# A change to a kernel

A Trainium2 kernel in Tile for eight cores. Each change is traced through the code before it is run; then its result is given, and at the end why.

## The inputs

From the reference program:

~~~python
kernel_name = 'mk_conv_preact_d2_conv_nchw64_r2_4a0ae2'
~~~

The reference program's inputs, by name, type and shape, before any split over the cores:

~~~text
x: bfloat16 [16, 32, 112, 112]
L1_conv_gn1_w: bfloat16 [32]
L1_conv_gn1_b: bfloat16 [32]
L1_conv_conv1_w: bfloat16 [32, 33, 3, 3]
L1_conv_conv1_b: bfloat16 [32]
L1_conv_gn2_w: bfloat16 [32]
L1_conv_gn2_b: bfloat16 [32]
L1_conv_conv2_w: bfloat16 [32, 33, 3, 3]
L1_conv_conv2_b: bfloat16 [32]
L1_conv_gn3_w: bfloat16 [32]
L1_conv_gn3_b: bfloat16 [32]
~~~

## The kernel

This version passes the check below.

~~~python
import numpy as np
import ml_dtypes
from concourse import mybir
import concourse.bass as bass
from concourse.replica_groups import get_dma_mask_from_physical
from concourse.libnrt import logical_to_physical_core_id, PhysicalAddress
F32 = mybir.dt.float32
BF = mybir.dt.bfloat16
ALU = mybir.AluOpType
AF = mybir.ActivationFunctionType
EPS = 1e-5
STEPS = 6
DT = 1.0 / STEPS
ORDER = ((1, 2, 3, 4, 5, 6, 0), (0, 1, 2, 3, 4, 5, 6))
N_ACT = 3
N_DVE = 7 - N_ACT
BIAS = 6.0
NPIX = 112 * 112
EB = 8
class Plan:
    def __init__(self):
        self.ops = []
        self.last_write = {}
        self.readers = {}
    def op(self, eng, dur, fn, r=(), w=(), after=0.0, bias=0.0):
        n = len(self.ops)
        deps = set()
        for k in r:
            if k in self.last_write:
                deps.add(self.last_write[k])
        for k in w:
            if k in self.last_write:
                deps.add(self.last_write[k])
            deps.update(self.readers.get(k, ()))
        deps.discard(n)
        for k in r:
            self.readers.setdefault(k, []).append(n)
        for k in w:
            self.last_write[k] = n
            self.readers[k] = []
        self.ops.append((eng, dur, fn, sorted(deps), after, bias))
    @staticmethod
    def hop(a, b):
        if a == b:
            return 0.0 if a == "PE" else 0.063
        if a == "PE":
            return 0.3
        if b == "PE":
            return 0.25
        return 0.14
    def order(self):
        n = len(self.ops)
        succ = [[] for _ in range(n)]
        for i, o in enumerate(self.ops):
            for d in o[3]:
                succ[d].append(i)
        rank = [0.0] * n
        for i in range(n - 1, -1, -1):
            e, dur, _, _, after, _ = self.ops[i]
            tail = max((self.hop(e, self.ops[j][0]) + after + rank[j] for j in succ[i]), default=0.0)
            rank[i] = dur + tail
        prio = [rank[i] + self.ops[i][5] for i in range(n)]
        need = [len(o[3]) for o in self.ops]
        ready = {}
        at = [0.0] * n
        for i in range(n):
            if need[i] == 0:
                ready.setdefault(self.ops[i][0], []).append(i)
        free = {}
        start = [0.0] * n
        left = n
        while left:
            best = None
            for e, lst in ready.items():
                if not lst:
                    continue
                t = max(free.get(e, 0.0), min(at[i] for i in lst))
                if best is None or t < best[0]:
                    best = (t, e)
            t, e = best
            cand = [i for i in ready[e] if at[i] <= t + 1e-9]
            i = max(cand, key=lambda j: prio[j])
            ready[e].remove(i)
            start[i] = t
            _, dur, _, _, after, _ = self.ops[i]
            free[e] = t + dur
            left -= 1
            for j in succ[i]:
                at[j] = max(at[j], t + dur + after + self.hop(e, self.ops[j][0]))
                need[j] -= 1
                if need[j] == 0:
                    ready.setdefault(self.ops[j][0], []).append(j)
        seq = sorted(range(n), key=lambda i: (start[i], i))
        self.span = max(start[i] + self.ops[i][1] for i in range(n))
        self.start = start
        return seq
def input_shard_spec():
    return {"x": (("core_a", "core_b", "hbm"), None, None, None)}
def _consts():
    n = 112
    k = np.arange(n)[:, None].astype(np.float64)
    m = np.arange(n)[None, :].astype(np.float64)
    d = np.cos(np.pi * (2.0 * m + 1.0) * k / (2.0 * n))
    s = np.full((n, 1), np.sqrt(2.0 / n))
    s[0, 0] = np.sqrt(1.0 / n)
    dct_t = (s * d).T
    ch = np.arange(128) % 32
    same = (ch[:, None] == ch[None, :]).astype(np.float32)
    g = np.concatenate([0.25 * same, same / (n * n), 0.25 * same * N_DVE / 7], axis=1).astype(np.float32)
    rep = (np.arange(32)[:, None] == ch[None, :]).astype(np.float32)
    sel = np.zeros((9, 3, 128), np.float32)
    for v in range(3):
        for t in (0, 1, 2):
            sel[3 * t, v, 0] = 1.0
            sel[3 * t + 2, v, 1] = 1.0
        if v == 1:
            sel[0:3, v, 2] = 1.0
            sel[0, v, 3] = -1.0
            sel[2, v, 4] = -1.0
        if v == 2:
            sel[6:9, v, 5] = 1.0
            sel[6, v, 6] = -1.0
            sel[8, v, 7] = -1.0
    ind = np.zeros((8, 6, 120), np.float32)
    for st in range(6):
        t = -st / STEPS
        ind[0, st, 0:8:2] = t
        ind[1, st, 1:8:2] = t
        e = ind[:, st, 8:]
        e[2, :] = t
        e[5, :] = t
        for r in (0, 3, 6):
            e[r, 0] = t
        for r in (1, 4, 7):
            e[r, 111] = t
    bf = ml_dtypes.bfloat16
    return dct_t.astype(bf), g, same.astype(bf), rep.astype(bf), sel.reshape(9, 384).astype(bf), ind.reshape(8, 720).astype(bf)
def kernel(tc, ins, outs):
    nc = tc.nc
    x, out = ins["x"], outs[0]
    PE, V, S, G = nc.tensor, nc.vector, nc.scalar, nc.gpsimd
    c_dct, c_g, c_same, c_rep, c_sel, c_ind = _consts()
    land = nc.dram_tensor("land", [16, 32, 112, 112], BF)
    with tc.sbuf_pool(name="sb", bufs=1) as sb, \
            tc.sbuf_pool(name="sm", bufs=4) as sm, \
            tc.psum_pool(name="psa", bufs=3) as psa, \
            tc.psum_pool(name="psb", bufs=3) as psb, \
            tc.psum_pool(name="pqa", bufs=1) as pqa, \
            tc.psum_pool(name="pqb", bufs=1) as pqb:
        ps, pq = (psa, psb), (pqa, pqb)
        d_dct = nc.inline_tensor(c_dct, name="c_dct")
        d_g = nc.inline_tensor(c_g, name="c_g")
        d_same = nc.inline_tensor(c_same, name="c_same")
        d_rep = nc.inline_tensor(c_rep, name="c_rep")
        d_sel = nc.inline_tensor(c_sel, name="c_sel")
        d_ind = nc.inline_tensor(c_ind, name="c_ind")
        dct = sb.tile([112, 112], BF, name="dct")
        gm = sb.tile([128, 384], F32, name="gm")
        same = sb.tile([128, 128], BF, name="same")
        rep = sb.tile([32, 128], BF, name="rep")
        sel = sb.tile([9, 3, 128], BF, name="sel")
        ind = sb.tile([128, 6, 120], BF, name="ind")
        wraw = [sb.tile([32, 33, 9], BF, name="wraw%d" % i) for i in range(2)]
        par = sb.tile([32, 6], BF, name="par")
        xh = [sb.tile([112, 32, 112], BF, name="xh%d" % i) for i in range(2)]
        xc = [sb.tile([128, 28, 112], BF, name="xc%d" % i) for i in range(2)]
        epst = sb.tile([128, 1], F32, name="epst")
        V.memset(epst[:], EPS)
        zero = sb.tile([128, 1], F32, name="zero")
        V.memset(zero[:], 0.0)
        warm = sb.tile([128, 1], F32, name="warm")
        S.activation(warm[:], epst[:], AF.Sqrt, bias=zero[:])
        G.memset(ind[:], 0.0)
        def load_x(i):
            nc.sync.dma_start(out=xh[i][:], in_=x[i].rearrange("c h w -> h c w"))
            for p in range(4):
                nc.sync.dma_start(out=xc[i][32 * p:32 * p + 32],
                                  in_=x[i].rearrange("c (i p) w -> p c i w", p=4)[p])
        nc.sync.dma_start(out=dct[:], in_=d_dct[:, :])
        load_x(0)
        nc.sync.dma_start(out=gm[:], in_=d_g[:, :])
        nc.sync.dma_start(out=same[:], in_=d_same[:, :])
        nc.sync.dma_start(out=rep[:], in_=d_rep[:, :])
        for j in range(2):
            nc.sync.dma_start(out=wraw[j][:].rearrange("o i t -> o (i t)"),
                              in_=ins["L1_conv_conv%d_w" % (j + 1)][:, :, :, :].rearrange("o i a b -> o (i a b)"))
        for j in range(3):
            nc.gpsimd.dma_start(out=par[:, 2 * j:2 * j + 1],
                                in_=ins["L1_conv_gn%d_w" % (j + 1)][:].rearrange("(c o) -> c o", o=1))
            nc.gpsimd.dma_start(out=par[:, 2 * j + 1:2 * j + 2],
                                in_=ins["L1_conv_gn%d_b" % (j + 1)][:].rearrange("(c o) -> c o", o=1))
        load_x(1)
        nc.sync.dma_start(out=sel[:].rearrange("a b c -> a (b c)"), in_=d_sel[:, :])
        nc.sync.dma_start(out=ind[0:8].rearrange("a b c -> a (b c)"), in_=d_ind[:, :])
        wb, wcor = [], []
        pp = sb.tile([128, 6], F32, name="pp")
        aw = sb.tile([128, 2], F32, name="aw")
        nbw = sb.tile([128, 2], F32, name="nbw")
        sg = sb.tile([128, 2], F32, name="sg")
        up = sb.tile([128, 4], F32, name="up")
        bk = sb.tile([128, 6, 2], F32, name="bk")
        def prep_weights():
            pv = pq[0].tile([128, 512], F32, name="pq")
            PE.matmul(pv[:, 0:6], lhsT=rep[:], rhs=par[:], start=True, stop=True)
            V.tensor_copy(pp[:], pv[:, 0:6])
            V.tensor_scalar(sg[:], pp[:, 0:4:2], 0.0, 2.0, op0=ALU.is_ge, op1=ALU.mult)
            V.tensor_scalar(sg[:], sg[:], -1.0, None, op0=ALU.add)
            V.tensor_tensor(aw[:], pp[:, 0:4:2], sg[:], op=ALU.mult)
            V.tensor_scalar(aw[:], aw[:], 1e-18, None, op0=ALU.max)
            V.reciprocal(nbw[:], aw[:])
            V.scalar_tensor_tensor(nbw[:], in0=nbw[:], scalar=-1.0, in1=pp[:, 1:4:2], op0=ALU.mult, op1=ALU.mult)
            V.tensor_scalar(up[:, 0:2], pp[:, 4:6], DT, None, op0=ALU.mult)
            V.tensor_scalar(up[:, 2:4], up[:, 0:2], sg[:, 0:1], None, op0=ALU.mult)
            V.memset(bk[:, 0], 0.0)
            for k in range(1, 6):
                V.tensor_scalar(bk[:, k, 0:1], up[:, 3:4], float(k), None, op0=ALU.mult)
                V.tensor_scalar(bk[:, k, 1:2], up[:, 3:4], 2.0 * k, None, op0=ALU.mult)
            idn = sb.tile([32, 32], BF, name="idn")
            V.tensor_scalar(idn[:], rep[:, 0:32], sg[0:32, 1:2], None, op0=ALU.mult)
            for j in range(2):
                ident = idn[:] if j == 0 else rep[:, 0:32]
                wp = sb.tile([32, 3, 5, 32], BF, name="wp%d" % j)
                G.memset(wp[:], 0.0)
                for dx in range(3):
                    G.tensor_copy(wp[:, dx, 1:4], wraw[j][:, 1:33, dx:9:3].rearrange("o i k -> o k i"))
                pw = pq[0].tile([128, 512], F32, name="pq")
                for dx in range(3):
                    for jj in range(2):
                        PE.matmul(pw[:, (dx * 2 + jj) * 32:(dx * 2 + jj) * 32 + 32],
                                  lhsT=wp[:, dx, 1 - jj:5 - jj, :], rhs=ident, start=True, stop=True)
                w = sb.tile([128, 3 + j, 3, 64], BF, name="wb%d" % j)
                wv = w[:].rearrange("p v a b -> p v (a b)")
                V.tensor_copy(wv[:, 0], pw[:, 0:192])
                V.tensor_copy(wv[0:64, 1], pw[64:128, 0:192])
                V.tensor_copy(wv[64:128, 1], pw[0:64, 0:192])
                if j == 0:
                    V.tensor_copy(wv[:, 2], wv[:, 1])
                    V.memset(w[0:32, 2, :, 0:32], 0.0)
                    V.memset(w[96:128, 2, :, 32:64], 0.0)
                else:
                    V.tensor_copy(wv[:, 2], wv[:, 0])
                    V.memset(w[0:32, 2, :, 0:32], 0.0)
                    V.tensor_copy(wv[:, 3], wv[:, 1])
                    V.memset(w[32:64, 3, :, 32:64], 0.0)
                wb.append(w)
                pt0 = pq[0].tile([128, 512], F32, name="pq")
                PE.matmul(pt0[0:9, 0:32], lhsT=wraw[j][:, 0, :], rhs=ident, start=True, stop=True)
                w0t = sb.tile([9, 32], BF, name="w0t%d" % j)
                V.tensor_copy(w0t[:], pt0[0:9, 0:32])
                pc = pq[0].tile([128, 512], F32, name="pq")
                for v in range(3):
                    PE.matmul(pc[:, 32 * v:32 * v + 32], lhsT=sel[:, v, :], rhs=w0t[:], start=True, stop=True)
                cs = []
                combos = ((0, 0), (2, 1)) if j == 0 else ((0, 0), (1, 0), (0, 2))
                for ci, (a, b) in enumerate(combos):
                    cw = sb.tile([128, 64], BF, name="cw%d%d" % (j, ci))
                    V.tensor_copy(cw[:, 0:32], pc[:, 32 * a:32 * a + 32])
                    V.tensor_copy(cw[:, 32:64], pc[:, 32 * b:32 * b + 32])
                    cs.append(cw)
                wcor.append(cs)
        plan = Plan()
        def flat(ap):
            return ap.rearrange("p a b -> p (a b)")
        def ts(n, w=4, ptr=2):
            return 0.07 + 0.06 * ptr + n * 112 / (0.96 * w) / 1000
        def act(n, ptr=0, acc=0):
            return 0.05 + n / 1200 + 0.093 * (ptr + acc)
        yb = [sb.tile([128, 28, 112], BF, name="y%d" % i) for i in range(2)]
        x1b = [sb.tile([128, 28, 112], BF, name="x1%d" % i) for i in range(2)]
        hx = [sb.tile([128, 28, 112], BF, name="hx%d" % i) for i in range(2)]
        pb = [sb.tile([128, 28, 112], BF, name="pb%d" % i) for i in range(2)]
        tb = [sb.tile([128, 28, 112], BF, name="tb%d" % i) for i in range(2)]
        o1b = [sb.tile([112, 112, 32], BF, name="o1%d" % i) for i in range(2)]
        Sn = [[sb.tile([128, 28, 116], BF, name="s%d%d" % (i, k)) for k in range(2)] for i in range(2)]
        Tn = [[sb.tile([128, 28, 116], BF, name="t%d%d" % (i, k)) for k in range(2)] for i in range(2)]
        ws = [[sb.tile([128, 3 + j, 3, 64], BF, name="ws%d%d" % (i, j)) for j in range(2)] for i in range(2)]
        for i in range(2):
            for k in range(2):
                for t in (Sn[i][k], Tn[i][k]):
                    G.memset(t[:, :, 0:2], 0.0)
                    G.memset(t[:, :, 114:116], 0.0)
        W1, W3 = aw, up
        def image(im):
            X = "ab"[im]
            bias = BIAS if im == 0 else 0.0
            def op(eng, dur, fn, r=(), w=(), after=0.0):
                plan.op(eng, dur, fn, [(im,) + k if isinstance(k, tuple) else (im, k) for k in r],
                        [(im,) + k if isinstance(k, tuple) else (im, k) for k in w], after, bias)
            def bl(name, b0, b1):
                return [(name, b) for b in range(b0, b1)]
            y, x1, h, pr, junk, o1 = yb[im], x1b[im], hx[im], tb[im], pb[im], o1b[im]
            box = {}
            slot = [0]
            def bank():
                slot[0] += 1
                return ("ps", slot[0] % 3)
            def new(key, shape, dt=F32, pool=None, name=None):
                box[key] = (pool or sm).tile(shape, dt, name=(name or key) + X)
                return box[key]
            def new_ps(key):
                box[key] = ps[im].tile([128, 4, 112], F32, name="pt")
                return box[key]
            def new_pq(key):
                box[key] = pq[im].tile([128, 512], F32, name="pq")
                return box[key]
            def acc(cols, lhs, rhs, start, stop):
                p = box["pq"][:, 448 + cols[0]:448 + cols[1]]
                for q in (0, 64):
                    PE.matmul(p[q:q + 64], lhsT=lhs[:, q:q + 64], rhs=rhs, start=start, stop=stop, skip_group_check=True)
            def stats(with_act, opened):
                if with_act:
                    def f():
                        if not opened:
                            new_pq("pq")
                        acc((0, 2), gm[:, 128:256], box["sa"][:, N_ACT - 1:N_ACT + 1], not opened, False)
                        for k in range(N_ACT - 1):
                            acc((0, 1), gm[:, 128:256], box["sa"][:, k:k + 1], False, False)
                    op("PE", 0.15, f, ["sa"], ["pq"])
                def f():
                    mv = new("mv", [128, 2])
                    V.bn_aggr(mv[:], box["st"][:].rearrange("p a b -> p (a b)"))
                op("DVE", 0.10, f, ["st"], ["mv"])
                def f():
                    mv = box["mv"]
                    V.scalar_tensor_tensor(mv[:, 1:2], in0=mv[:, 0:1], scalar=mv[:, 0:1], in1=mv[:, 1:2],
                                           op0=ALU.mult, op1=ALU.add)
                op("DVE", 0.13, f, ["mv"], ["mv"])
                def f():
                    if not with_act:
                        new_pq("pq")
                    acc((0, 2), gm[:, 256:384] if with_act else gm[:, 0:128], box["mv"][:], not with_act, True)
                op("PE", 0.1, f, ["mv"], ["pq"])
                def f():
                    va = new("va", [128, 4])
                    V.tensor_copy(va[:, 3:4], box["pq"][:, 448:449])
                op("DVE", 0.07, f, ["pq"], ["va"])
                def f():
                    va = box["va"]
                    V.scalar_tensor_tensor(va[:, 0:1], in0=va[:, 3:4], scalar=va[:, 3:4], in1=box["pq"][:, 449:450],
                                           op0=ALU.mult, op1=ALU.subtract, reverse1=True)
                op("DVE", 0.13, f, ["pq", "va"], ["va"])
                op("ACT", 0.19, lambda: S.activation(box["va"][:, 1:2], box["va"][:, 0:1], AF.Sqrt, bias=epst[:, 0:1]),
                   ["va"], ["sd"])
                op("DVE", 0.08, lambda: V.reciprocal(box["va"][:, 2:3], box["va"][:, 1:2]), ["sd"], ["rc"])
            def scale_weights(j, sd, rc):
                def f():
                    q = new("q%d" % j, [128, 1])
                    V.tensor_tensor(q[:], rc(), aw[:, j:j + 1], op=ALU.mult)
                op("DVE", 0.07, f, ["rc"], ["q"])
                nw = 576 + 192 * j
                op("ACT", act(nw, 1), lambda: S.activation(
                    ws[im][j][:].rearrange("p v a b -> p (v a b)"), wb[j][:].rearrange("p v a b -> p (v a b)"),
                    AF.Copy, scale=box["q%d" % j][:, 0:1]), ["q"], [("ws", j)])
            def threshold(k, sd, m, rd):
                def f():
                    tau = new("tau", [128, 1])
                    V.scalar_tensor_tensor(tau[:], in0=sd(), scalar=nbw[:, k:k + 1], in1=m(), op0=ALU.mult, op1=ALU.add)
                op("DVE", 0.13, f, rd, ["tau"])
            def norm(sname, stile, ci, b0, b1):
                op("DVE", ts(b1 - b0), lambda: V.tensor_scalar(
                    Sn[im][ci][:, b0:b1, 2:114], stile[:, b0:b1], box["tau"][:, 0:1], box["tau"][:, 0:1],
                    op0=ALU.max, op1=ALU.subtract),
                   ["tau"] + bl(sname, b0, b1), bl(("S%d" % ci), b0, b1))
            def copy(eng, ci, half, d0, d1, s0):
                lo, hi = (0, 64) if half == 0 else (64, 128)
                n = d1 - d0
                d, s_ = Tn[im][ci][lo:hi, d0:d1], Sn[im][ci][lo:hi, s0:s0 + n]
                rd, wr = bl("S%d" % ci, s0, s0 + n), bl("T%d%d" % (ci, half), d0, d1)
                if eng == "DVE":
                    op("DVE", 0.06 + n * 116 * 0.00026, lambda: V.tensor_copy(d, s_), rd, wr)
                elif eng == "POOL":
                    op("POOL", 0.1 + n * 116 * 0.00088, lambda: G.tensor_copy(d, s_), rd, wr)
                else:
                    op("SP", 0.56, lambda: nc.sync.dma_start(out=d, in_=s_), rd, wr, after=1.9 + n * 0.041)
            def shift(eng, ci, b0, b1):
                if ci == 0:
                    copy(eng, 0, 0, b0, b1, b0)
                    a = max(b0, 1)
                    copy(eng, 0, 1, a, b1, a - 1)
                    if b0 == 0:
                        copy(eng, 0, 1, 0, 1, 27)
                else:
                    copy(eng, 1, 1, b0, b1, b0)
                    e = min(b1, 27)
                    copy(eng, 1, 0, b0, e, b0 + 1)
                    if b1 == 28:
                        copy(eng, 1, 0, 27, 28, 0)
            def conv(ci, step, prod):
                s_, t_ = Sn[im][ci], Tn[im][ci]
                w = ws[im][ci]
                srcs = ((t_, 1), (s_, 0)) if ci == 0 else ((s_, 0), (t_, 1))
                corr = step > 0
                iN = ind[:, step, 0:8].rearrange("p (a b) -> p a b", b=2)
                iE = ind[:, step, 8:120]
                def mms(key, b):
                    pt = new_ps(key)
                    lists = [[], []]
                    for hf in range(2):
                        o = pt[64 * hf:64 * hf + 64]
                        seam = None
                        if hf == 0 and b == 0:
                            seam, wv, cv = 0, 2, wcor[ci][1]
                        elif ci == 1 and hf == 1 and b == 6:
                            seam, wv, cv = 3, 3, wcor[ci][2]
                        tl, wn = srcs[hf]
                        r0, r1 = 0, 4
                        if seam is not None:
                            r0, r1 = (1, 4) if seam == 0 else (0, 3)
                            for dx in range(3):
                                lists[hf].append((o[:, seam], w[:, wv, dx], tl[:, 4 * b + seam, dx + 1:dx + 113]))
                            if corr:
                                lists[hf].append((o[:, seam], cv[:], iE))
                        for dx in range(3):
                            lists[hf].append((o[:, r0:r1], w[:, wn, dx], tl[:, 4 * b + r0:4 * b + r1, dx + 1:dx + 113]))
                        if corr:
                            lists[hf].append((o[:, r0:r1, 0:112:111], wcor[ci][0][:], iN[:, r0:r1]))
                    for q in range(max(len(lists[0]), len(lists[1]))):
                        for hf in range(2):
                            if q < len(lists[hf]):
                                oo, l, r_ = lists[hf][q]
                                PE.matmul(oo, lhsT=l, rhs=r_, start=q == 0, stop=q == len(lists[hf]) - 1,
                                          skip_group_check=True)
                def start():
                    new("st", [128, N_DVE, 6], name="sv")
                    new("sa", [128, 8])
                    if prod:
                        new_pq("pq")
                first = True
                for n, b in enumerate(ORDER[ci]):
                    key = "pt%d%d%d" % (ci, n, step)
                    bk_ = bank()
                    rd = [("ws", ci)] + bl("S%d" % ci, 4 * b, 4 * b + 4) + bl("T%d0" % ci, 4 * b, 4 * b + 4) + \
                        bl("T%d1" % ci, 4 * b, 4 * b + 4)
                    seamy = b == 0 or (ci == 1 and b == 6)
                    def f(key=key, b=b, n=n):
                        if n == 0:
                            start()
                        mms(key, b)
                    op("PE", 0.95 if seamy else 0.75, f, rd, [bk_] + (["pq"] + [("pqx", k) for k in range(7)] if prod and n == 0 else []))
                    hb = h[:, 4 * b:4 * b + 4]
                    hk = bl("h", 4 * b, 4 * b + 4)
                    if n < N_ACT:
                        op("ACT", act(448, 0, 1), lambda key=key, hb=hb, n=n: S.activation(
                            hb, box[key][:], AF.Copy, accum_out=box["sa"][:, n:n + 1]), [bk_], hk + [("sa", n)])
                        if n == N_ACT - 1:
                            b0 = 4 * ORDER[ci][0]
                            op("ACT", act(448 * N_ACT, 0, 1), lambda b0=b0: S.activation(
                                junk[:, b0:b0 + 4 * N_ACT], h[:, b0:b0 + 4 * N_ACT], AF.Square,
                                accum_out=box["sa"][:, N_ACT:N_ACT + 1]),
                               bl("h", b0, b0 + 4 * N_ACT) + [("sa", k) for k in range(N_ACT)], ["sa", "junk"])
                    else:
                        stw = ["st"] if n == 6 else [("st", n)]
                        str_ = [("st", k) for k in range(N_ACT, 6)] if n == 6 else []
                        if n >= 5:
                            op("DVE", 0.54, lambda key=key, n=n: V.bn_stats(box["st"][:, n - N_ACT], flat(box[key][:])),
                               [bk_] + str_, stw + [("bnk", n)])
                            op("ACT", act(448), lambda key=key, hb=hb: S.activation(hb, box[key][:], AF.Copy),
                               [bk_, ("bnk", n)], hk + [bk_])
                        else:
                            op("ACT", act(448), lambda key=key, hb=hb: S.activation(hb, box[key][:], AF.Copy), [bk_], hk)
                            op("DVE", 0.54, lambda hb=hb, n=n: V.bn_stats(box["st"][:, n - N_ACT], flat(hb)),
                               hk, stw)
                    if prod:
                        op("POOL", 0.99, lambda b=b, hb=hb: G.tensor_tensor(
                            pr[:, 4 * b:4 * b + 4], y[:, 4 * b:4 * b + 4], hb, op=ALU.mult),
                           hk + bl("y", 4 * b, 4 * b + 4), bl("pr", 4 * b, 4 * b + 4))
                if prod:
                    for n, b in enumerate(ORDER[ci]):
                        def f(n=n, b=b):
                            for q in (0, 64):
                                PE.matmul(box["pq"][q:q + 64, 0:448], lhsT=same[:, q:q + 64],
                                          rhs=flat(pr[:, 4 * b:4 * b + 4]), start=n == 0, stop=n == 6,
                                          skip_group_check=True)
                        op("PE", 0.23, f, bl("pr", 4 * b, 4 * b + 4), ["pq", ("pqx", 0)] if n == 0 else [("pqx", n)])
            for b in range(7):
                def f(b=b):
                    if b == 0:
                        new("st", [128, 7, 6])
                    V.bn_stats(box["st"][:, b], flat(xc[im][:, 4 * b:4 * b + 4]))
                op("DVE", 0.54, f, ["xc"], ["st"])
            for g in range(8):
                bk_ = bank()
                def f(g=g):
                    pt = new_ps("d%d" % g)
                    for c in range(4):
                        PE.matmul(pt[0:112, c], lhsT=xh[im][:, 4 * g + c, :], rhs=dct[:], start=True, stop=True,
                                  skip_group_check=True)
                op("PE", 0.4, f, ["xh"], [bk_])
                op("ACT", act(448), lambda g=g: S.activation(
                    o1[:, :, 4 * g:4 * g + 4].rearrange("p k c -> p c k"), box["d%d" % g][0:112], AF.Copy),
                   [bk_], [("o1", g)])
            stats(False, False)
            op("DVE", 0.01, lambda: box.__setitem__("vx", box["va"]), ["va", "rc"], ["vx"])
            for b in range(7):
                bk_ = bank()
                def f(b=b):
                    pt = new_ps("e%d" % b)
                    for k in range(4):
                        i = 4 * b + k
                        PE.matmul(pt[:, k], lhsT=o1[:, 4 * i:4 * i + 4, :], rhs=dct[:], start=True, stop=True,
                                  skip_group_check=True)
                op("PE", 0.4, f, [("o1", g) for g in range(8)], [bk_])
                def f(b=b):
                    pt = box["e%d" % b]
                    if b == 0:
                        V.memset(pt[0:32, 0, 0:1], 0.0)
                    V.scalar_tensor_tensor(flat(x1[:, 4 * b:4 * b + 4]), in0=flat(pt[:]), scalar=box["vx"][:, 2:3],
                                           in1=flat(xc[im][:, 4 * b:4 * b + 4]), op0=ALU.mult, op1=ALU.add)
                op("DVE", 0.6, f, [bk_, "vx"], bl("x1", 4 * b, 4 * b + 4))
                def f(b=b):
                    if b == 0:
                        new("st", [128, 7, 6])
                    V.bn_stats(box["st"][:, b], flat(x1[:, 4 * b:4 * b + 4]))
                op("DVE", 0.54, f, bl("x1", 4 * b, 4 * b + 4), ["st"])
            stats(False, False)
            def f():
                v0 = new("v0", [128, 4])
                V.tensor_tensor(v0[:, 0:1], box["va"][:, 2:3], sg[:, 0:1], op=ALU.mult)
                V.scalar_tensor_tensor(v0[:, 1:2], in0=box["va"][:, 3:4], scalar=-1.0, in1=v0[:, 0:1],
                                       op0=ALU.mult, op1=ALU.mult)
                V.scalar_tensor_tensor(v0[:, 2:3], in0=box["va"][:, 0:1], scalar=box["va"][:, 2:3],
                                       in1=box["va"][:, 2:3], op0=ALU.mult, op1=ALU.mult)
                box["vy"] = v0[:, 2:3]
            op("DVE", 0.45, f, ["va", "rc"], ["v0", "vy"])
            CH = ((2, 8), (8, 18), (18, 28), (0, 2))
            for b0, b1 in CH:
                op("DVE", ts(b1 - b0), lambda b0=b0, b1=b1: V.tensor_scalar(
                    y[:, b0:b1], x1[:, b0:b1], box["v0"][:, 0:1], box["v0"][:, 1:2], op0=ALU.mult, op1=ALU.add),
                   ["v0"] + bl("x1", b0, b1), bl("y", b0, b1))
            def y_scale():
                def f():
                    sd = new("sdy", [128, 2])
                    S.activation(sd[:, 0:1], box["vy"], AF.Sqrt, bias=epst[:, 0:1])
                op("ACT", 0.19, f, ["vy"], ["sdy"])
                op("DVE", 0.08, lambda: V.reciprocal(box["sdy"][:, 1:2], box["sdy"][:, 0:1]), ["sdy"], ["rc"])
            y_scale()
            for step in range(STEPS):
                last = step == STEPS - 1
                mean = (lambda: zero[:]) if step == 0 else (lambda step=step: bk[:, step, 0:1])
                threshold(0, lambda: box["sdy"][:, 0:1], mean, ["sdy"])
                scale_weights(0, None, lambda: box["sdy"][:, 1:2])
                norm("y", y, 0, 2, 8)
                shift("DVE", 0, 4, 8)
                norm("y", y, 0, 8, 18)
                shift("POOL", 0, 8, 12)
                shift("POOL", 0, 12, 16)
                norm("y", y, 0, 18, 28)
                shift("SP", 0, 16, 28)
                norm("y", y, 0, 0, 2)
                shift("SP", 0, 0, 4)
                if last:
                    for b0 in range(0, 28, 4):
                        op("DVE", ts(4, 4, 1), lambda b0=b0: V.tensor_scalar(
                            pr[:, b0:b0 + 4], y[:, b0:b0 + 4], sg[:, 0:1], None, op0=ALU.mult),
                           bl("y", b0, b0 + 4), bl("pr", b0, b0 + 4))
                        op("POOL", 0.99, lambda b0=b0: G.tensor_tensor(
                            y[:, b0:b0 + 4], pr[:, b0:b0 + 4], x1[:, b0:b0 + 4], op=ALU.add),
                           bl("pr", b0, b0 + 4), bl("y", b0, b0 + 4))
                conv(0, step, False)
                stats(True, False)
                scale_weights(1, None, lambda: box["va"][:, 2:3])
                threshold(1, lambda: box["va"][:, 1:2], lambda: box["va"][:, 3:4], ["sd", "va"])
                norm("h", h, 1, 0, 6)
                shift("DVE", 1, 0, 4)
                norm("h", h, 1, 6, 14)
                shift("POOL", 1, 4, 8)
                shift("POOL", 1, 8, 12)
                norm("h", h, 1, 14, 28)
                shift("SP", 1, 12, 20)
                shift("SP", 1, 20, 28)
                conv(1, step, not last)
                stats(True, not last)
                u = 0 if last else 2
                def f(u=u):
                    sc = new("sc", [128, 2])
                    V.tensor_tensor(sc[:, 0:1], box["va"][:, 2:3], up[:, u:u + 1], op=ALU.mult)
                    V.scalar_tensor_tensor(sc[:, 1:2], in0=box["va"][:, 3:4], scalar=sc[:, 0:1], in1=up[:, u + 1:u + 2],
                                           op0=ALU.mult, op1=ALU.subtract, reverse1=True)
                op("DVE", 0.26, f, ["va", "rc"], ["sc"])
                if not last:
                    def f():
                        sx = new("sx", [128, 4])
                        S.activation(flat(junk[:, 0:4]), box["pq"][:, 0:448], AF.Copy, scale=2.0 / NPIX,
                                     accum_out=sx[:, 0:1])
                    op("ACT", act(448, 0, 1), f, [("pqx", k) for k in range(7)], ["sx", "junk"])
                    def f(step=step):
                        sx, va, sc = box["sx"], box["va"], box["sc"]
                        V.scalar_tensor_tensor(sx[:, 1:2], in0=va[:, 3:4], scalar=bk[:, step, 1:2], in1=sx[:, 0:1],
                                               op0=ALU.mult, op1=ALU.subtract, reverse1=True)
                        V.scalar_tensor_tensor(sx[:, 2:3], in0=va[:, 0:1], scalar=sc[:, 0:1], in1=sx[:, 1:2],
                                               op0=ALU.mult, op1=ALU.add)
                        V.scalar_tensor_tensor(sx[:, 3:4], in0=sx[:, 2:3], scalar=sc[:, 0:1], in1=box["vy"],
                                               op0=ALU.mult, op1=ALU.add)
                        box["vy"] = sx[:, 3:4]
                    op("DVE", 0.52, f, ["sx", "va", "sc", "vy"], ["vy"])
                    y_scale()
                for k, (b0, b1) in enumerate(CH):
                    hb, ybk = h[:, b0:b1], y[:, b0:b1]
                    op("DVE", ts(b1 - b0), lambda hb=hb: V.tensor_scalar(
                        hb, hb, box["sc"][:, 0:1], box["sc"][:, 1:2], op0=ALU.mult, op1=ALU.add),
                       ["sc"] + bl("h", b0, b1), bl("h", b0, b1))
                    op("DVE", 0.06 + (b1 - b0) * 112 / 1920, lambda hb=hb, ybk=ybk: V.tensor_tensor(
                        ybk, ybk, hb, op=ALU.add), bl("h", b0, b1) + bl("y", b0, b1), bl("y", b0, b1))
        prep_weights()
        image(0)
        image(1)
        seq = plan.order()
        print("PLAN", plan.span)
        E = mybir.EngineType
        with tc.manual_schedule(engines={E.PE, E.DVE, E.Activation, E.Pool, E.SP}):
            for i in seq:
                plan.ops[i][2]()
        with tc.collective(replica_groups=[list(range(8))], shared_outs=[land[:]], sems=8) as cc:
            for arm in tc.SwitchCoreId([mybir.EngineType.Pool, mybir.EngineType.SP]):
                rank = arm.logical % 8
                tgt = logical_to_physical_core_id(arm.logical - rank, arm.node_id_4)
                pa = PhysicalAddress.from_phys(tgt, node_id=arm.node_id_4)
                if rank == 0:
                    cc.wait_entry_barrier(synchronizes=[land[:]])
                    for s in range(2):
                        for p in range(4):
                            nc.sync.dma_start(out=out[s].rearrange("c (i p) w -> p c i w", p=4)[p],
                                              in_=yb[s][32 * p:32 * p + 32])
                    for r in range(1, 8):
                        src = logical_to_physical_core_id(arm.logical + r, arm.node_id_4)
                        n = bin(get_dma_mask_from_physical(src, tgt)).count("1")
                        cc.wait_inc(cc.sems[r], 2 * n, acquire=[land[2 * r:2 * r + 2]])
                        nc.sync.dma_start(out=out[2 * r:2 * r + 2].rearrange("b c h w -> (b c) (h w)"),
                                          in_=land[2 * r:2 * r + 2].rearrange("b c h w -> (b c) (h w)"))
                else:
                    m = get_dma_mask_from_physical(int(arm) % 128, tgt)
                    bits = [i for i in range(16) if m >> i & 1]
                    n = len(bits) // 4
                    for s in range(2):
                        cc.remote_dma_fused([bass.RemoteDMATransfer(
                            dma_engine_mask=sum(1 << q for q in bits[n * p:n * p + n]),
                            srcs=[yb[s][32 * p:32 * p + 32].rearrange("c i w -> c (i w)")],
                            dsts=[bass.Dst(land[2 * rank + s].rearrange("c (i p) w -> p c i w", p=4)[p],
                                           rid=pa.rid, pnc=pa.pnc, write_sem=cc.sems[rank].sem)],
                            alu_op=bass.HOSTGEN_ALU_COPY) for p in range(4)])
~~~

## The check

Each version is built for the chip and then run in the instruction-level simulator with its race detector on. The run must end, and the outputs must be finite and agree with the reference within bounds. A version can fail by a data race, a semaphore race, a deadlock, NaN or inf, wrong values, a read of memory that it has not written, or a refusal by the build. The simulator fills memory that was never written with NaN and refuses most reads of bytes that still belong to an earlier tile. Tile gives a tile its slot at its first write; tiles of one tag take their slots in the order in which the code first writes them, while other ready work may be reordered; a deadlock over slots is found when the kernel is built. The race detector takes semaphore waits and drains, with what follows from them, as order. Queue order serves between TensorE's matmuls and transposes, except in the row-tile case below; on another engine it does not order a compute instruction's write after an earlier compute instruction's read, whatever the distance. It also counts as data races, when nothing orders them, two engines on one PSUM bank and 32-partition quadrant, reads included; two matmuls from different row tiles of one tiling mode into one bank and quadrant; and two Pool instructions in which different Q7 cores both read or both write the same 16 partitions, the cores being counted from each operand's start partition. A wait on an engine's compute instruction covers its earlier compute instructions. Most reads of SBUF or PSUM bytes last written under another tensor's name are refused, padding included.

## Change 1, to the kernel above

~~~diff
--- before.py
+++ after.py
@@ -14,7 +14,7 @@
 ORDER = ((1, 2, 3, 4, 5, 6, 0), (0, 1, 2, 3, 4, 5, 6))
 N_ACT = 3
 N_DVE = 7 - N_ACT
-BIAS = 6.0
+BIAS = 14.0
 NPIX = 112 * 112
 EB = 8
 class Plan:
@@ -608,8 +608,11 @@
         print("PLAN", plan.span)
         E = mybir.EngineType
         with tc.manual_schedule(engines={E.PE, E.DVE, E.Activation, E.Pool, E.SP}):
+            done=set()
             for i in seq:
-                plan.ops[i][2]()
+                for d in plan.ops[i][3]:
+                    if d not in done: print("BAD", i, d, plan.ops[i][0], plan.ops[i][2].__code__.co_firstlineno, plan.ops[d][0], plan.ops[d][2].__code__.co_firstlineno, plan.start[i], plan.start[d])
+                plan.ops[i][2](); done.add(i)
         with tc.collective(replica_groups=[list(range(8))], shared_outs=[land[:]], sems=8) as cc:
             for arm in tc.SwitchCoreId([mybir.EngineType.Pool, mybir.EngineType.SP]):
                 rank = arm.logical % 8
~~~

### Trace

1. Hunk one changes `BIAS = 6.0` to `BIAS = 14.0`. The constant is read in `bias = BIAS if im == 0 else 0.0`, so it alters only the emission order of the planned ops. No shape, tag, bank or semaphore is edited.
   Hunk two adds the set `done`, a print over the dependencies, and `done.add(i)`. The call `plan.ops[i][2]()` stays, once per op.

2. Is the added print legal Python? The op tuple is `(eng, dur, fn, sorted(deps), after, bias)`: index 3 is the dependency list, 0 the engine name, 2 the function. Every planned function is a lambda or a nested `def`, so `__code__.co_firstlineno` exists. `plan.start` is set by `self.start = start` before `order()` returns. Nothing is emitted by the print.

3. Can the new priority place an op before one of its dependencies? `order()` starts an op only when `need[j] == 0`, and `at[j] = max(at[j], t + dur + after + self.hop(...))`. Every dur is positive, the smallest being 0.01, and hops are at least 0. So start[j] > start[d], and the sort by `(start[i], i)` keeps declared edges at any bias. The BAD line cannot print.

4. Does the bias disturb the choice inside one image? `prio[i] = rank[i] + self.ops[i][5]`, and all ops of image 0 receive the same 14. Ranks do not change. What moves is arbitration between images: on a shared engine, image 1 wins only when its rank leads by more than 14, formerly 6. Times inside each image therefore can shift.

5. Do the images share tiles? `new` appends X, so the `sm` tags are apart; `ps[im]` and `pq[im]` are apart; y, x1, h, pr, junk, S, T and ws are indexed by im. Common tiles such as gm, aw, up, bk, wb and wcor are written in setup or `prep_weights()`, traced before the plan. Interleaving cannot swap data.

6. PSUM slots: each image has three "pt" buffers, and `bank()` gives 1, 2, 0, 1 and so on. The fourth op depends on all readers of the first by WAR key, and the last likewise three back. At any point in the emitted order at most three tiles have outstanding readers. The single "pq" buffer is renewed by `new_pq`; its earlier readers lie upstream through va, sc, vy, sdy, tau, S and conv. No slot cycle is visible.

7. An undeclared edge: `start()` runs only in conv n = 0 and makes new "st" and "sa", while conv n = 1 has no edge on n = 0. Could n = 1 be emitted first? For ci 0, n = 0 needs two DVE copies of rows 4 to 8, each about 0.18; n = 1 needs two Pool copies of about 0.51 each after the norm of rows 8 to 18. A DVE delay from the other image could reverse them. A mere swap does no harm: PE n = 1 at t ends at t + 0.75, ACT n = 1 follows the 0.3 hop at t + 1.05, and n = 0 emitted before then has already made "sa". Only a longer stall puts the accumulator in the old tile. The exact timetable cannot be computed from the page by hand.

8. A second undeclared edge: product matmul n = 0 writes ["pq", ("pqx", 0)], the others only ("pqx", n), yet n = 0 carries `start=n == 0`. The Trainium skill's PSUM page says such a first matmul clears the bank's written bits, so it must come first. Products run on Pool at 0.99 each, fed by ACT in PE order; n = 0 is ready first when conv n = 0 is first, and its rank is high because `stats` needs "pq". The order holds in the ordinary case.

9. Does a new interleaving raise a hardware hazard? Same-engine and cross-engine waits come from tile accesses in emission order, so a legal order is synchronized again. The final collective follows the plan and is untouched.

10. Weighing: declared edges hold at every bias by step 3. The riskiest point is step 7, a late conv n = 0 of image 1, which would read unwritten columns of "sa" or "st"; the early DVE shift closes it under the ordinary timing but no key enforces it. The dependency print hints at a hunt for trouble, without showing any. A pass is the narrow forecast.

Verdict before the run: it passes the check (chance of passing: 51 in 100).

### Result

The version read memory that it had not written, or went out of bounds.

~~~text
concourse.bass_interp.WorkerFailure: Worker process crashed during simulation: 1 (exit code 1), 2 (exit code 1), 3 (exit code 1), 4 (exit code 1), 5 (exit code 1), 6 (exit code 1), 7 (exit code 1), 8 (exit code 1)
Worker 1 raised RuntimeError: Attempt to read data for sbuf tensor sab_1349 (id: 123) accessed memory that's partially uninitialized
(The other workers' errors are in this exception's `raised`, and on stderr.)
~~~

## Trying a fix

Step 7 found this fault. The message's `sab` is image 1's "sa" tile, partly unwritten because `start()` renewed it after another bank's `accum_out` was emitted. Raising `BIAS` to 14.0 exposed the missing edge from conv n = 0. Step 8's product edge is missing likewise.

~~~diff
--- before.py
+++ after.py
@@ -437,5 +437,6 @@
                             start()
                         mms(key, b)
-                    op("PE", 0.95 if seamy else 0.75, f, rd, [bk_] + (["pq"] + [("pqx", k) for k in range(7)] if prod and n == 0 else []))
+                    op("PE", 0.95 if seamy else 0.75, f, rd + (["open"] if n else []),
+                       [bk_] + ([] if n else ["open"]) + (["pq"] + [("pqx", k) for k in range(7)] if prod and n == 0 else []))
                     hb = h[:, 4 * b:4 * b + 4]
                     hk = bl("h", 4 * b, 4 * b + 4)
@@ -472,5 +473,6 @@
                                           rhs=flat(pr[:, 4 * b:4 * b + 4]), start=n == 0, stop=n == 6,
                                           skip_group_check=True)
-                        op("PE", 0.23, f, bl("pr", 4 * b, 4 * b + 4), ["pq", ("pqx", 0)] if n == 0 else [("pqx", n)])
+                        op("PE", 0.23, f, bl("pr", 4 * b, 4 * b + 4) + ([("pqx", 0)] if n else []),
+                           ["pq", ("pqx", 0)] if n == 0 else [("pqx", n)])
             for b in range(7):
                 def f(b=b):
~~~

Every conv matmul group after n = 0 now follows `start()`, so all writers of "sa" and "st" use the new tiles. Product n = 0, which clears the bank's bits, precedes the other products. The edges point forward in plan order and cannot form a cycle; no tile or slot is added. The remaining risk is another undeclared edge that the new timetable exposes, but the other tile renewals appear to lie downstream of their earlier readers. Chance of passing: 87 in 100.

The patched version passed the check.

The run bears out the missing edge. The two hunks ran together, so it does not prove the product edge alone; it was not run on a chip. The `"open"` key cures the fault: every lookup of the new "sa" and "st" follows `start()`. It gives up running a later bank's conv matmuls before n = 0. An op of its own for `start()`, kept behind the earlier lookups of `box["sa"]`, `box["st"]` and `box["pq"]` and read by the ACT and DVE statistics ops, would order less.

## Why change 1 failed

The rule comes from the code: a closure that looks up `box["sa"]` when it is emitted needs a declared edge from the op that rebinds the name. Tile orders accesses to the tile actually named; it cannot redirect a sum already sent to the previous conv's tile. The kernel before the change has the same gap, and its order at BIAS 6.0 protected it. On a chip the failing order would sum stale bytes.

The trace in hindsight. Step 7 found the mechanism, and step 10 then closed it: "the early DVE shift closes it under the ordinary timing but no key enforces it". Ordinary timing was assumed, although step 4 had said that times inside each image can shift. `prio[i] = rank[i] + self.ops[i][5]` now lets image 0's ready DVE ops pass image 1's unless image 1's rank leads by more than 14, while Pool may be free for image 1. The inversion needed only a long enough delay of n = 0 in one of image 1's eleven convs after its first; in the first, `box["sa"]` would not exist yet. The forecast of a pass rests on that error.

Step 7's "A mere swap does no harm" is also unsafe: it assumes that PE takes n = 0 right after n = 1, but a ready PE op of image 0, with its 14, can go between them and push n = 0 past t + 1.05.

Step 4 is imprecise: image 1 also wins whenever no op of image 0 is ready. Step 3 is right, but it covers declared edges only.

Step 8's missing edge, product n = 0 before the others with `start=n == 0`, was likewise closed on an ordinary order. The patched version declares it; no run showed that order broken.

To carry over. When a change alters emission priorities in a planned schedule, check each Python-side rebinding such as `box["sa"]` for a declared edge to every op that looks it up. Usual timing does not replace that edge.
